# A change to a kernel

A Trainium2 kernel in raw Bass. Each change is traced through the code before it is run; then its result is given, and at the end why.

## The inputs

From the reference program:

~~~python
kernel_name = 'mk_gnn_ffn_d1_gnn_r8_fc1e0b'
~~~

The reference program's inputs, by name, type and shape:

~~~text
x: float32 [12500, 256]
src: int32 [200000]
dst: int32 [200000]
edge_weight: float32 [200000]
L0_gnn_c1_w1: float32 [256, 256]
L0_gnn_c1_b1: float32 [256]
L0_gnn_c1_w2: float32 [256, 256]
L0_gnn_c1_b2: float32 [256]
L0_gnn_c1_g: float32 [256]
L0_gnn_c1_b: float32 [256]
L0_gnn_bn1_g: float32 [256]
L0_gnn_bn1_b: float32 [256]
L0_gnn_c2_w1: float32 [256, 256]
L0_gnn_c2_b1: float32 [256]
L0_gnn_c2_w2: float32 [256, 256]
L0_gnn_c2_b2: float32 [256]
L0_gnn_c2_g: float32 [256]
L0_gnn_c2_b: float32 [256]
L0_gnn_bn2_g: float32 [256]
L0_gnn_bn2_b: float32 [256]
L0_ffn_Wr: float32 [256, 8]
L0_ffn_br: float32 [8]
L0_ffn_W1: float32 [8, 256, 256]
L0_ffn_b1: float32 [8, 256]
L0_ffn_g1: float32 [8, 256]
L0_ffn_be1: float32 [8, 256]
L0_ffn_m1: float32 [8, 256]
L0_ffn_v1: float32 [8, 256]
L0_ffn_W2: float32 [8, 256, 256]
L0_ffn_b2: float32 [8, 256]
L0_ffn_g2: float32 [8, 256]
L0_ffn_be2: float32 [8, 256]
L0_ffn_m2: float32 [8, 256]
L0_ffn_v2: float32 [8, 256]
L0_ffn_Wo: float32 [8, 256, 256]
L0_ffn_bo: float32 [8, 256]
~~~

## The kernel

This version passes the check below. Parts that the changes do not touch are left out, as marked.

~~~python
def build(nc, a, out):
    import math
    import concourse.bass as bass
    from concourse import mybir
    from contextlib import ExitStack
    fp32, f32r, i32 = mybir.dt.float32, mybir.dt.float32r, mybir.dt.int32
    ALU, ACT, AX = mybir.AluOpType, mybir.ActivationFunctionType, mybir.AxisListType
    P = 128
    N, C = a["x"].shape
    E = a["src"].shape[0]
    NX = a["L0_ffn_Wr"].shape[1]
    KC = C // P
    TPC = 4
    CH = TPC * P
    NCH = -(-N // CH)
    ET = -(-E // P)
    GT = 4
    GE = GT * P
    NG = -(-E // GE)
    GB = -(-NG // P)
    GW = GB * P
    TW = NG + NG % 2
    NB = -(-N // P)
# ... lines 24 to 29 left out
    USED = [[3, 2, 1, 0], [3, 2, 1, 0, 4]]
    RUNS = [(m, n, w, win) for w, runs in SHEETS for m, n, win in runs]
    SEGS, SHEET = [], []
# ... lines 33 to 40 left out
    SHEET_S = [sum(count for count, w in SHEET[:i]) for i in range(len(SHEET) + 1)]
    FGL = [SEG_G[SHEET_S[len(used)]] for used in USED]
    FG = FGL[1]
    FB = -(-FG // P)
    FR = [min(P, FG - b * P) for b in range(FB)]
    seg_of = [k for k, (n, w, win) in enumerate(SEGS) for _ in range(n)]
    SLOPE, FLOOR = 5, 15
# ... lines 48 to 73 left out
    def sem(name):
        return top.enter_context(nc.semaphore(name))
# ... lines 76 to 97 left out
    ZERO_Q = [q + 5 for q in HOT_Q]
# ... lines 99 to 113 left out
    with top:
        ident = sb(top, "ident", [P, P])
# ... lines 116 to 118 left out
        ones_row = sb(top, "ones_row", [1, P])
# ... lines 120 to 150 left out
        src_col = sb(edges, "src_col", [P, GT * TW], i32)
        rel_col = sb(edges, "rel_col", [P, GT * TW])
        ew_col = sb(edges, "ew_col", [P, GT * TW])
        base_row = sb(edges, "base_row", [1, GW], i32)
        lane = sb(edges, "lane", [P, P])
        far = sb(edges, "far", [1, 1], i32)
        seg_i = sb(edges, "seg_i", [1, len(SEGS)], i32)
        key_col = sb(edges, "key_col", [P, GT * FG])
        low_col = sb(edges, "low_col", [P, GT * FG])
# ... lines 160 to 165 left out
        def first_layer():
            with ExitStack() as s:
# ... lines 168 to 171 left out
                raw = {"src": in_agg(0, i32), "dst": in_agg(1, i32), "ew": in_agg(2)}
                src_f, dst_f = in_agg(3), in_agg(4)
                col_row, rel_row, past_row, key_row, high_row, low_row = (
                    agg[:, 1, i * FB * GE:(i + 1) * FB * GE].rearrange("p (b e) -> p b e", e=GE) for i in range(6))
                high_i = agg[:, 1, 6 * FB * GE:7 * FB * GE].bitcast(i32).rearrange("p (b e) -> p b e", e=GE)
# ... lines 177 to 180 left out
                past_c = sb(s, "past_c", [P, FB])
# ... lines 182 to 185 left out
                seg_row = sb(s, "seg_row", [1, FB * P])
                last_row, win_row = sb(s, "last_row", [1, FB * P]), sb(s, "win_row", [1, FB * P])
                seg_c, shift_c = sb(s, "seg_c", [P, 3 * FB]), sb(s, "shift_c", [P, FB])
                tile_min, window_f = sb(s, "tile_min", [P, FB * GT]), sb(s, "window_f", [P, FB * GT])
                window_i = sb(s, "window_i", [P, FB * GT], i32)
                group_min = sb(s, "group_min", [P, GB])
                group_max = sb(s, "group_max", [P, GB])
                span = sb(s, "span", [P, 1])
                limit = sb(s, "limit", [P, GB])
                base_i = sb(s, "base_i", [GB, P], i32)
                prow = [sb(s, f"prow{i}", [P, P]) for i in range(3)]
                brow = sb(s, "brow", [1, 2 * C])
                X = [sb(s, f"a_x{i}", [P, TPC, C]) for i in range(3)]
# ... lines 199 to 202 left out
                pT = [ps(s, f"a_pt{i}", [P, KC * CH]) for i in range(2)]
# ... lines 204 to 206 left out
                cent_a, cent_v = sem("a_cent_a"), sem("a_cent_v")
                turned, evac = sem("a_turned"), sem("a_evac")
                init, clear = sem("init"), sem("clear")
# ... lines 210 to 233 stand in the diff
                bounds = [(ready[c] + 1, (c + 1) * CH) for c in range(FRONT_C[0], NCH - 1) if ready[c] + 1 < NG]
                least_of_groups = [(FGL[0], bounds[0][0], 0)] + [
                    (lo, hi, node) for (lo, node), (hi, _) in zip(bounds, bounds[1:] + [(NG, N)]) if hi > lo]
                full_blocks, last_groups, last_edges = NG // P, E // GE - (NG // P) * P, E % GE
                n_index = 1 + bool(last_groups) + bool(last_edges)
                with nc.Block() as block:
                    @block.sync
                    def _(g):
                        def load(c):
# ... lines 243 to 245 left out
                            for j, k, r, d in rows(a["x"], c):
                                g.dma_start(X[c % 3][0:r, j:j + k, :], d).then_inc(rows_in[c % 3], 16)
# ... lines 248 to 261 left out
                    def _(g):
                        g.memset(ident[:, :], 0.0).then_inc(init, 1)
                        g.wait_ge(init, 1)
                        g.affine_select(out=ident[:, :], in_=ident[:, :], compare_op=ALU.not_equal, fill=1.0, base=0,
                                        pattern=[[-1, P]], channel_multiplier=1).then_inc(init, 1)
                        g.memset(eps_ln[:, :], LN_EPS).then_inc(init, 1)
                        g.memset(eps_ffn[:, :], FFN_EPS).then_inc(init, 1)
                        g.memset(wr_raw[:, :, :], 0.0).then_inc(init, 1)
                        g.memset(br_col[:, :], 0.0).then_inc(init, 1)
                        g.memset(ones_row[:, :], 1.0).then_inc(init, 1)
                        g.iota(lane[:, :], pattern=[[1, P]], base=0, channel_multiplier=0,
                               allow_small_or_imprecise_dtypes=True).then_inc(init, 1)
                        g.memset(one_col[:, :], 1.0).then_inc(init, 1)
                        g.memset(zero_col[:, :], 0.0).then_inc(init, 1)
# ... lines 276 to 284 left out
                        ins.then_inc(init, 1)
# ... lines 286 to 292 left out
                        g.wait_ge(clear, 3)
                        for n, dram, landed in (("src", a["src"], src_in), ("dst", a["dst"], dst_in),
                                                ("ew", a["edge_weight"], ew_in)):
                            lo = full_blocks * P * GE
                            g.dma_start(raw[n][:, 0:full_blocks, :],
                                        dram[0:lo].rearrange("(b p e) -> p b e", p=P, e=GE)).then_inc(landed, 16)
                            if last_groups:
                                g.dma_start(raw[n][0:last_groups, GB - 1, :],
                                            dram[lo:lo + last_groups * GE].rearrange("(p e) -> p e", e=GE)).then_inc(landed, 16)
                            if last_edges:
                                lo += last_groups * GE
                                g.dma_start(raw[n][last_groups:last_groups + 1, GB - 1, 0:last_edges],
                                            dram[lo:E].rearrange("(p e) -> p e", p=1)).then_inc(landed, 16)
                                if n == "dst":
                                    need = GE - last_edges
                                    g.dma_start(raw[n][last_groups:last_groups + 1, GB - 1, last_edges:GE],
                                                dram[E - need:E].rearrange("(p e) -> p e", p=1)).then_inc(landed, 16)
                        g.wait_ge(init, 6)
                        g.dma_start(bo_sb[:, :], a["L0_ffn_bo"]).then_inc(par_in, 16)
                        g.dma_start(br_col[0:NX, :], a["L0_ffn_br"].rearrange("(p n) -> p n", n=1)).then_inc(par_in, 16)
                        g.dma_start(wr_raw[:, :, 0:NX], a["L0_ffn_Wr"].rearrange("(k p) n -> p k n", p=P)).then_inc(par_in, 16)
                        for i, n in enumerate(conv_names):
                            g.dma_start(prow[2][KC * i:KC * (i + 1), :],
                                        a[n].rearrange("(m p) -> m p", p=P)).then_inc(par_in, 16)
                        for layer in range(2):
                            for i, n in enumerate(("g", "b", "be", "m", "v")):
# ... lines 319 to 324 stand in the diff
                        g.dma_start(w1[:, :, :], conv_weight("w1", 0)).then_inc(w1_in, 16)
                        for l in range(2):
                            g.dma_start(brow[0:1, l * C:(l + 1) * C],
                                        a[f"L0_gnn_c{l + 1}_b1"].rearrange("(p n) -> p n", p=1)).then_inc(bias_in, 16)
                        g.wait_ge(init, 4)
                        for i in range(NCH + 4):
                            c = i - 2
                            if 0 <= c < NCH:
                                g.wait_ge(turned, c + 1)
                                if c >= 2:
                                    g.wait_ge(prod, c - 1)
                                nn = nodes(c)
# ... lines 337 to 342 stand in the diff
                                if c >= 2:
                                    g.wait_ge(turned, c - 1)
                                for j, r in tiles(c)[0:TPC - 1]:
                                    ins = g.activation(Y[c % 2][0:r, j, :], X[c % 3][0:r, j, :], ACT.Identity,
# ... lines 347 to 356 left out
                            if c < NCH:
                                g.wait_ge(aggr, c + 1)
                                for j, k, r in groups(c):
                                    v = mv_of(c)[0:r, j:j + k, 1]
# ... lines 361 to 367 stand in the diff
                                g.wait_ge(idx, SEG)
# ... lines 369 to 392 stand in the diff
                            g.memset(raw[n][:, GB - 1, :], 0).then_inc(clear, 1)
                        for i in range(NCH + 4):
                            c = i - 1
                            if 0 <= c < NCH:
                                if c >= 2:
                                    g.wait_ge(turned, c - 1)
                                if len(tiles(c)) == TPC:
                                    j, r = tiles(c)[TPC - 1]
                                    g.tensor_scalar(Y[c % 2][0:r, j, :], X[c % 3][0:r, j, :], mv_of(c)[0:r, j, 0:1], None,
                                                    ALU.subtract).then_inc(cent_v, 1)
# ... lines 403 to 408 left out
                            if 0 <= c < NCH:
# ... lines 410 to 415 left out
                                for j, r in tiles(c):
                                    ins = g.scalar_tensor_tensor(
                                        H[c % 3][0:r, j, :], pH[c % 2][0:r, j, :], mv_of(c)[0:r, j, 1:2], b1_all[0][0:r, :],
                                        ALU.mult, ALU.add)
                                ins.then_inc(biased, 1)
                            c = i
                            if c < NCH:
                                g.wait_ge(rows_in[c % 3], dma_value(c, 3))
                                for j, r in tiles(c):
                                    ins = g.bn_stats(ST[c % 2][0:r, j, :], X[c % 3][0:r, j, :])
# ... lines 426 to 431 left out
                                for j, k, r in groups(c):
                                    ins = g.tensor_scalar(mv_of(c)[0:r, j:j + k, 2], mv_of(c)[0:r, j:j + k, 0], -1.0, None, ALU.mult)
                                ins.then_inc(minus, 1)
                            if i == 1:
                                flat = pH[1][:, :, :].rearrange("p j n -> p (j n)")
                                g.wait_ge(side_p, BIASES)
                                for l in range(2):
# ... lines 439 to 468 stand in the diff
                                                    flat[0:1, SEG_G[k]:SEG_G[k + m]].rearrange("o (m n) -> o m n", n=n), AX.X, ALU.min)
                                if FG < FB * P:
                                    g.tensor_copy(seg_row[:, FG:FB * P], flat[0:1, FG:FB * P])
                                g.tensor_copy(base_f[:, :], flat[0:GB, 0:P]).then_inc(idx, 1)
                                g.wait_ge(idx, GMIN)
                                for (m, n, w, win), k in zip(RUNS, RUN_S):
                                    g.tensor_copy(seg_row[:, SEG_G[k]:SEG_G[k + m]].rearrange("o (m n) -> o m n", n=n),
                                                  seg_min[:, k:k + m].unsqueeze(2).broadcast_to([1, m, n]))
                                g.tensor_copy(base_i[:, :], base_f[:, :])
# ... lines 478 to 530 stand in the diff
                                for layer in range(2):
                                    ins = g.tensor_reduce(least[:, 1 + layer:2 + layer], seg_min[:, 0:SHEET_S[len(USED[layer])]], AX.X, ALU.max)
                                ins.then_inc(late, 1)
                                g.wait_ge(late, 2)
                                g.tensor_tensor(under_row, least_row, base_r, ALU.subtract)
                                g.tensor_tensor(over_row, base_r, most_row, ALU.subtract)
                                for layer in range(2):
                                    v = least[:, 1 + layer:2 + layer]
                                    ins = g.tensor_scalar(v, v, float(W_SEG - FRONT_C[layer] * CH), None, ALU.add)
                                ins.then_inc(late, 1)
                                g.wait_ge(late, 3)
                                g.tensor_reduce(least[:, 0:1], under_row, AX.X, ALU.max)
                                g.tensor_reduce(least[:, 3:4], over_row, AX.X, ALU.max).then_inc(late, 1)
                                g.wait_ge(late, 4)
                                g.tensor_reduce(least[:, 4:5], least[:, 0:4], AX.X, ALU.max).then_inc(late, 1)
# ... lines 546 to 561 stand in the diff
                                    ins = g.tensor_copy(dst[:, :], pT[(i - 1) % 2][:, k * P:k * P + w])
                                ins.then_inc(par_v, 1)
                        g.wait_ge(base_ld, 16)
                        g.wait_ge(window_st, 16 * FB)
                        g.memset(base_i[0:1, 0:1], 0)
                    @block.tensor
                    def _(g):
                        g.wait_ge(init, 2)
                        for i in range(NCH + 4):
                            c = i - 2
                            if 0 <= c < NCH:
# ... lines 573 to 575 left out
                                if c >= 2:
                                    g.wait_ge(evac, c - 1)
                                if c + 1 == I_REL:
                                    g.wait_ge(idx, GMIN)
# ... lines 580 to 586 stand in the diff
                                    g.wait_ge(par_v, 1)
                                for j, r in tiles(c):
                                    for k in range(KC):
# ... lines 590 to 595 stand in the diff
                                if c == 0:
                                    g.wait_ge(w1_in, 16)
                                if c == 1:
# ... lines 599 to 606 left out
                            if i == 1:
                                flat = pH[1][:, :, :].rearrange("p j n -> p (j n)")
                                g.wait_ge(init, 7)
                                g.wait_ge(bias_in, 32)
# ... lines 611 to 662 stand in the diff
        F0 = [f * GT for f in FGL]
        NTL = [ET - f for f in F0]
        NQL = [NG - f for f in FGL]
# ... lines 666 to 672 left out
        far_sem = {n: sem(f"far_{n}") for n in ("idx", "gathered", "landed", "onehot", "sums", "added", "fixed", "split",
                                                "whole", "turned", "kept", "stored")}
# ... lines 675 to 691 left out
        def hot(layer, t):
            f, j = HOT_G[layer][t // GT], t % GT
            n, w, win = SEGS[seg_of[f]]
# ... lines 695 to 753 left out
        for layer in range(2):
            at = []
            for k in ADD_SEQ[layer]:
                i, j = SEG_AT[k]
                last = unit_at[layer][NB * (USED[layer].index(i) + 1) - 1]
# ... lines 759 to 766 left out
        for layer in range(2):
# ... lines 768 to 770 left out
            at, last = [], ZERO_Q[layer] + 3 - gap
            for c in seq:
                last = max(free[c], last + gap if last + gap < n_q - 4 else last)
# ... lines 774 to 789 left out
        def aggregate(layer):
            with ExitStack() as s:
# ... lines 792 to 840 left out
                def turns(g, start=None, window=None, tile=None, after=None, chunk=None):
# ... lines 842 to 857 left out
                with nc.Block() as block:
                    @block.sync
                    def _(g):
                        if layer == 0:
                            g.wait_ge(window_st, 16 * FB)
# ... lines 863 to 866 left out
                        def load(a):
# ... lines 868 to 870 left out
                            if hg == 0 and i in MADE[layer]:
                                last = made.index(SHEET_S[i + 1] - 1)
# ... lines 873 to 894 left out
                    def _(g):
                        def gather(t):
# ... lines 897 to 900 left out
                            g.indirect_dma_start(G[t % R], None, h_dram[layer], bass.IndirectOffsetOnAxis(
                                ap=src_col[:, col:col + 1], axis=0)).then_inc(ga[t % R], 16)
# ... lines 903 to 907 left out
                        def tile(q, j):
                            g.tensor_copy(far_idx[:, :], src_col[:, bass.ds(q + j * TW, 1)]).then_inc(far_sem["idx"], 1)
# ... lines 910 to 921 left out
                    def _(g):
                        def hot_products(t):
                            f, j, m, w, win = hot(layer, t)
# ... lines 925 to 1006 left out
                    def _(g):
                        def clear(m, part=0, parts=1):
# ... lines 1009 to 1046 left out
                        if layer == 0:
                            for k in range(KC):
                                g.activation(agg[:, k, 0:UPPER[0]], zero_col[:, :].broadcast_to([P, UPPER[0]]), ACT.Copy).then_inc(agg_set, 1)
# ... lines 1050 to 1110 left out
                    def _(g):
# ... lines 1112 to 1121 left out
                        def hot_rows(t):
                            f, j, m, w, win = hot(layer, t)
# ... lines 1124 to 1130 left out
                        def hot_add(t):
                            f, j, m, w, win = hot(layer, t)
# ... lines 1133 to 1150 left out
                        def seg_add(n):
# ... lines 1152 to 1159 left out
                            win = agg[:, :, bass.ds(base, w)]
# ... lines 1161 to 1201 left out
                        for q in range(NQ):
# ... lines 1203 to 1209 left out
                            win = agg[:, :, bass.ds(base, wide)]
# ... lines 1211 to 1249 left out
                        def tile(q, j):
# ... lines 1251 to 1256 left out
                            win = agg[:, :, bass.ds(base, P)]
# ... lines 1258 to 1968 left out
        def sb_right(name, shape, dt=fp32):
            return top.enter_context(nc.sbuf_tensor(name, shape, dt, side="right"))
# ... lines 1971 to 1997 left out
~~~

## The check

Each version is built for the chip and then run in the instruction-level simulator with its race detector on. The run must end, and the outputs must be finite and agree with the reference within bounds. A version can fail by a data race, a semaphore race, a deadlock, NaN or inf, wrong values, a read of memory that it has not written, or a refusal by the build. The simulator fills memory that was never written with NaN and refuses most reads of bytes that still belong to an earlier tile.

## Change 1, to the kernel above

~~~diff
--- before.py
+++ after.py
@@ -210,24 +210,22 @@
                 w1_in, bias_in, par_in = sem("w1_in"), sem("bias_in"), sem("par_in")
                 src_in, dst_in, ew_in = sem("src_in"), sem("dst_in"), sem("ew_in")
                 spread_v = sem("spread_v")
-                idx = sem("idx")
+                idx, edge, spans = sem("idx"), sem("edge"), sem("spans")
                 side_p = sem("side_p")
-                BIASES, MINS, SEG_COLS, SPANS, TURNS = 1, 2, 3, 4, 4
+                BIASES, MINS, SEG_COLS, TURNS = 1, 2, 3, 3
                 turn_a, par_v = sem("turn_a"), sem("par_v")
                 base_st, base_ld = sem("base_st"), sem("base_ld")
                 late = sem("late")
-                SRC, DST, MIN, MAX, HIGH_I, HIGH, LOW = range(1, 8)
-                REL = LOW + GB
-                GMIN = REL + 2
-                (SEG, SEGC, SHIFT, COL, WINDOW, WINDOW_I, TILE_REL, PAST, KEY_IN, PAST_C, KEY, WIDE, FAR_MAX, WIDE_MAX,
-                 SPAN) = range(GMIN + 1, GMIN + 16)
-                SPAN_ALL, FAR = SPAN + 1, SPAN + 3
+                (SRC, DST, HIGH, HIGH_N, LOW, REL, SHIFT, COL, WINDOW, WINDOW_I, TILE_REL, KEY_HIGH, PAST, KEY_IN, KEY) = range(1, 16)
+                MIN, TILE_MIN, MAX, HIGH_I, GMIN, SEG, SEGC, GMAX, PAST_C, WIDE, FAR_MAX, WIDE_MAX = range(1, 13)
+                SPAN, SPAN_ALL, FAR = 1, 2, 4
                 per = (KC * CH) // GE
                 turns = [(what, list(range(lo, min(lo + per, GB))))
                          for lo in range(0, GB, per) for what in ("src", "ew", "dst")] + [("front", [b]) for b in range(FB)]
                 NT = len(turns)
-                I_INDEX, I_REL, I_SEG, I_BASE, I_TURN = 5, 6, 7, 8, 9
-                I_PAR = I_TURN + NT
+                I_INDEX, I_REL, I_SEG, I_TURN = 5, 6, 7, 8
+                I_BASE, I_PAR = I_TURN + NT, I_TURN + NT + 1
+                SPANS = TURNS + NT + 1
                 assert I_PAR < NCH
                 def mv_of(c):
                     return ln1[:, c * TPC:(c + 1) * TPC, :]
@@ -319,6 +317,44 @@
                                 w = NX * KC
                                 g.dma_start(prow[layer][w * i:w * (i + 1), :],
                                             a[f"L0_ffn_{n}{layer + 1}"].rearrange("e (m p) -> (e m) p", p=P)).then_inc(par_in, 16)
+                        low, last, win = (seg_c[:, n * FB:(n + 1) * FB] for n in range(3))
+                        by_tile = [v.rearrange("p b (j e) -> p (b j) e", e=P) for v in (rel_row, col_row)]
+                        g.wait_ge(src_in, 16 * n_index)
+                        g.tensor_copy(src_f[:, :, :], raw["src"][:, :, :]).then_inc(edge, 1)
+                        g.wait_ge(dst_in, 16 * (n_index + bool(last_edges)))
+                        g.tensor_copy(dst_f[:, :, :], raw["dst"][:, :, :]).then_inc(edge, 1)
+                        g.wait_ge(idx, HIGH_I)
+                        g.tensor_copy(high_row, high_i).then_inc(edge, 1)
+                        g.wait_ge(edge, HIGH)
+                        g.tensor_scalar(low_row, high_row, float(P), None, ALU.mult).then_inc(edge, 1)
+                        g.wait_ge(edge, HIGH_N)
+                        g.tensor_tensor(low_row, low_row, src_f[:, 0:FB, :], ALU.subtract).then_inc(edge, 1)
+                        g.wait_ge(idx, MAX)
+                        g.tensor_tensor(dst_f[:, :, :], dst_f[:, :, :], group_min[:, :].unsqueeze(2).broadcast_to([P, GB, GE]),
+                                        ALU.subtract).then_inc(edge, 1)
+                        g.wait_ge(idx, SEGC)
+                        g.tensor_tensor(shift_c[:, :], group_min[:, 0:FB], low, ALU.subtract).then_inc(edge, 1)
+                        g.wait_ge(edge, SHIFT)
+                        g.tensor_tensor(col_row[:, :, :], dst_f[:, 0:FB, :], shift_c[:, :].unsqueeze(2).broadcast_to([P, FB, GE]),
+                                        ALU.add).then_inc(edge, 1)
+                        for b in range(FB):
+                            ins = g.tensor_scalar(window_f[:, b * GT:(b + 1) * GT], tile_min[:, b * GT:(b + 1) * GT],
+                                                  low[:, b:b + 1], last[:, b:b + 1], ALU.subtract, ALU.min)
+                        ins.then_inc(edge, 1)
+                        g.wait_ge(edge, WINDOW)
+                        g.tensor_copy(window_i[:, :], window_f[:, :]).then_inc(edge, 1)
+                        g.tensor_tensor(by_tile[0], by_tile[1], window_f[:, :].unsqueeze(2).broadcast_to([P, FB * GT, P]),
+                                        ALU.subtract).then_inc(edge, 1)
+                        for b in range(FB):
+                            ins = g.tensor_scalar(key_row[:, b, :], high_row[:, b, :], win[:, b:b + 1], None, ALU.mult)
+                        ins.then_inc(edge, 1)
+                        g.wait_ge(edge, KEY_HIGH)
+                        for b in range(FB):
+                            ins = g.tensor_scalar(past_row[:, b, :], rel_row[:, b, :], win[:, b:b + 1], -65536.0, ALU.is_ge, ALU.mult)
+                        ins.then_inc(edge, 1)
+                        g.tensor_tensor(key_row, key_row, rel_row[:, :, :], ALU.add).then_inc(edge, 1)
+                        g.wait_ge(edge, KEY_IN)
+                        g.tensor_tensor(key_row, key_row, past_row, ALU.add).then_inc(edge, 1)
                     N_PAR = 3 + len(conv_names) + 10
                     @block.scalar
                     def _(g):
@@ -337,6 +373,24 @@
                                 g.activation(YT[c % 2][:, :, 0:nn],
                                              pT[c % 2][:, :].rearrange("p (k n) -> p k n", k=KC)[:, :, 0:nn],
                                              ACT.Copy).then_inc(evac, 1)
+                            if I_TURN <= i < I_TURN + NT:
+                                what, bs = turns[i - I_TURN]
+                                dstbuf = {"src": src_col, "ew": ew_col, "dst": rel_col, "front": None}[what]
+                                g.wait_ge(side_p, TURNS + i - I_TURN + 1)
+                                if what == "front":
+                                    b, r = bs[0], FR[bs[0]]
+                                    for n, x in enumerate((key_col, low_col)):
+                                        ins = g.activation(
+                                            x[:, :].rearrange("p (j f) -> p j f", f=FG)[:, :, b * P:b * P + r],
+                                            pT[(i - 1) % 2][:, n * GE:(n + 1) * GE].rearrange("p (j f) -> p j f", f=P)[:, :, 0:r],
+                                            ACT.Copy)
+                                    bs = []
+                                for n, gb in enumerate(bs):
+                                    ins = g.activation(
+                                        dstbuf[:, :].rearrange("p (j q) -> p j q", q=TW)[:, :, gb * P:min((gb + 1) * P, TW)],
+                                        pT[(i - 1) % 2][:, n * GE:(n + 1) * GE].rearrange("p (j q) -> p j q", q=P)[
+                                            :, :, 0:min(P, TW - gb * P)], ACT.Copy)
+                                ins.then_inc(turn_a, 1)
                             c = i - 1
                             if 0 <= c < NCH:
                                 g.wait_ge(minus, c + 1)
@@ -361,7 +415,7 @@
                                     ins = g.activation(v, v, ACT.Sqrt, bias=eps_ln[0:r, :])
                                 ins.then_inc(sd, 1)
                             if i == I_BASE:
-                                g.wait_ge(idx, WINDOW_I)
+                                g.wait_ge(edge, WINDOW_I)
                                 for b, r in enumerate(FR):
                                     g.dma_start(window_dram[b * P:b * P + r, :], window_i[0:r, b * GT:(b + 1) * GT]).then_inc(window_st, 16)
                             if i == I_SEG:
@@ -369,24 +423,6 @@
                                 g.dma_start(base_dram, base_i[:, :]).then_inc(base_st, 16)
                                 g.wait_ge(base_st, 16)
                                 g.dma_start(base_row[:, :], base_dram.rearrange("(o b) p -> o (b p)", o=1)).then_inc(base_ld, 16)
-                            if I_TURN <= i < I_TURN + NT:
-                                what, bs = turns[i - I_TURN]
-                                dstbuf = {"src": src_col, "ew": ew_col, "dst": rel_col, "front": None}[what]
-                                g.wait_ge(side_p, TURNS + i - I_TURN + 1)
-                                if what == "front":
-                                    b, r = bs[0], FR[bs[0]]
-                                    for n, x in enumerate((key_col, low_col)):
-                                        ins = g.activation(
-                                            x[:, :].rearrange("p (j f) -> p j f", f=FG)[:, :, b * P:b * P + r],
-                                            pT[(i - 1) % 2][:, n * GE:(n + 1) * GE].rearrange("p (j f) -> p j f", f=P)[:, :, 0:r],
-                                            ACT.Copy)
-                                    bs = []
-                                for n, gb in enumerate(bs):
-                                    ins = g.activation(
-                                        dstbuf[:, :].rearrange("p (j q) -> p j q", q=TW)[:, :, gb * P:min((gb + 1) * P, TW)],
-                                        pT[(i - 1) % 2][:, n * GE:(n + 1) * GE].rearrange("p (j q) -> p j q", q=P)[
-                                            :, :, 0:min(P, TW - gb * P)], ACT.Copy)
-                                ins.then_inc(turn_a, 1)
                     @block.vector
                     def _(g):
                         for n in ("src", "dst", "ew"):
@@ -439,30 +475,34 @@
                                     ins = g.tensor_copy(b1_all[l][:, :], flat[:, l * C:(l + 1) * C])
                                 ins.then_inc(spread_v, 1)
                             if i == I_INDEX:
-                                g.wait_ge(clear, 3)
-                                g.wait_ge(src_in, 16 * n_index)
-                                g.tensor_copy(src_f[:, :, :], raw["src"][:, :, :]).then_inc(idx, 1)
-                                g.wait_ge(dst_in, 16 * (n_index + bool(last_edges)))
-                                g.tensor_copy(dst_f[:, :, :], raw["dst"][:, :, :]).then_inc(idx, 1)
-                                g.wait_ge(idx, DST)
+                                g.wait_ge(edge, DST)
                                 g.tensor_reduce(group_min[:, :], dst_f[:, :, :], AX.X, ALU.min).then_inc(idx, 1)
-                                g.tensor_reduce(group_max[:, :], dst_f[:, :, :], AX.X, ALU.max)
                                 g.tensor_reduce(tile_min[:, :], dst_f[:, 0:FB, :].rearrange("p b (j e) -> p (b j) e", e=P), AX.X,
                                                 ALU.min).then_inc(idx, 1)
+                                g.tensor_reduce(group_max[:, :], dst_f[:, :, :], AX.X, ALU.max).then_inc(idx, 1)
                                 g.tensor_single_scalar(high_i, raw["src"][:, 0:FB, :], P.bit_length() - 1,
                                                        ALU.arith_shift_right).then_inc(idx, 1)
-                                g.wait_ge(idx, HIGH_I)
-                                g.tensor_copy(high_row, high_i).then_inc(idx, 1)
-                                g.wait_ge(idx, HIGH)
-                                g.scalar_tensor_tensor(low_row, high_row, float(P), src_f[:, 0:FB, :], ALU.mult,
-                                                       ALU.subtract).then_inc(idx, 1)
+                            if i == I_TURN + NT // 2:
+                                g.tensor_tensor(group_max[:, :], group_max[:, :], group_min[:, :], ALU.subtract).then_inc(idx, 1)
+                                g.wait_ge(edge, PAST)
+                                g.tensor_reduce(past_c[:, :], past_row, AX.X, ALU.min).then_inc(idx, 1)
+                                g.wait_ge(init, 11)
+                                g.wait_ge(idx, GMAX)
+                                g.scalar_tensor_tensor(limit[:, :], group_max[:, :], float(SLOPE), limit[:, :], ALU.mult,
+                                                       ALU.is_ge).then_inc(idx, 1)
+                                g.wait_ge(idx, WIDE)
+                                for b, r in enumerate(FR):
+                                    ins = g.scalar_tensor_tensor(group_max[0:r, b:b + 1], past_c[0:r, b:b + 1], -P / 65536.0,
+                                                                 group_max[0:r, b:b + 1], ALU.mult, ALU.max)
+                                ins.then_inc(idx, 1)
+                                g.wait_ge(idx, FAR_MAX)
+                                g.scalar_tensor_tensor(group_max[:, :], limit[:, :], float(P), group_max[:, :],
+                                                       ALU.mult, ALU.max).then_inc(idx, 1)
+                            if i == I_BASE - 1:
+                                g.wait_ge(idx, WIDE_MAX)
+                                g.tensor_reduce(span[:, :], group_max[:, :], AX.X, ALU.max).then_inc(spans, 1)
                             if i == I_REL:
                                 flat = pT[(i - 1) % 2]
-                                g.wait_ge(idx, MAX)
-                                for e in range(GB):
-                                    g.tensor_scalar(dst_f[:, e, :], dst_f[:, e, :], group_min[:, e:e + 1], None,
-                                                    ALU.subtract).then_inc(idx, 1)
-                                g.tensor_tensor(group_max[:, :], group_max[:, :], group_min[:, :], ALU.subtract).then_inc(idx, 1)
                                 g.wait_ge(side_p, MINS)
                                 for (m, n, w, win), k in zip(RUNS, RUN_S):
                                     g.tensor_reduce(seg_min[:, k:k + m],
@@ -478,53 +518,12 @@
                                 g.tensor_copy(seg_i[:, :], seg_min[:, :]).then_inc(idx, 1)
                             if i == I_SEG:
                                 flat = pT[(i - 1) % 2]
-                                low, last, win = (seg_c[:, n * FB:(n + 1) * FB] for n in range(3))
-                                by_tile = [v.rearrange("p b (j e) -> p (b j) e", e=P) for v in (rel_row, col_row)]
                                 g.wait_ge(side_p, SEG_COLS)
                                 g.tensor_copy(seg_c[:, :], flat[:, 0:3 * FB]).then_inc(idx, 1)
-                                g.wait_ge(idx, SEGC)
-                                g.tensor_tensor(shift_c[:, :], group_min[:, 0:FB], low, ALU.subtract).then_inc(idx, 1)
-                                g.wait_ge(idx, SHIFT)
-                                for b in range(FB):
-                                    ins = g.tensor_scalar(col_row[:, b, :], dst_f[:, b, :], shift_c[:, b:b + 1], None, ALU.add)
-                                ins.then_inc(idx, 1)
-                                for b in range(FB):
-                                    ins = g.tensor_scalar(window_f[:, b * GT:(b + 1) * GT], tile_min[:, b * GT:(b + 1) * GT],
-                                                          low[:, b:b + 1], last[:, b:b + 1], ALU.subtract, ALU.min)
-                                ins.then_inc(idx, 1)
-                                g.wait_ge(idx, WINDOW)
-                                g.tensor_copy(window_i[:, :], window_f[:, :]).then_inc(idx, 1)
-                                g.tensor_tensor(by_tile[0], by_tile[1], window_f[:, :].unsqueeze(2).broadcast_to([P, FB * GT, P]),
-                                                ALU.subtract).then_inc(idx, 1)
-                                g.wait_ge(idx, TILE_REL)
-                                for b in range(FB):
-                                    ins = g.tensor_scalar(past_row[:, b, :], rel_row[:, b, :], win[:, b:b + 1], None, ALU.is_ge)
-                                ins.then_inc(idx, 1)
-                                for b in range(FB):
-                                    ins = g.scalar_tensor_tensor(key_row[:, b, :], high_row[:, b, :], win[:, b:b + 1], rel_row[:, b, :],
-                                                                 ALU.mult, ALU.add)
-                                ins.then_inc(idx, 1)
-                                g.wait_ge(idx, KEY_IN)
-                                g.tensor_reduce(past_c[:, :], past_row, AX.X, ALU.max).then_inc(idx, 1)
-                                g.scalar_tensor_tensor(key_row, past_row, -65536.0, key_row, ALU.mult, ALU.add).then_inc(idx, 1)
-                                g.wait_ge(idx, KEY)
-                                g.wait_ge(init, 11)
-                                g.scalar_tensor_tensor(limit[:, :], group_max[:, :], float(SLOPE), limit[:, :], ALU.mult,
-                                                       ALU.is_ge).then_inc(idx, 1)
-                                g.wait_ge(idx, WIDE)
-                                for b, r in enumerate(FR):
-                                    ins = g.scalar_tensor_tensor(group_max[0:r, b:b + 1], past_c[0:r, b:b + 1], float(P),
-                                                                 group_max[0:r, b:b + 1], ALU.mult, ALU.max)
-                                ins.then_inc(idx, 1)
-                                g.wait_ge(idx, FAR_MAX)
-                                g.scalar_tensor_tensor(group_max[:, :], limit[:, :], float(P), group_max[:, :],
-                                                       ALU.mult, ALU.max).then_inc(idx, 1)
-                                g.wait_ge(idx, WIDE_MAX)
-                                g.tensor_reduce(span[:, :], group_max[:, :], AX.X, ALU.max).then_inc(idx, 1)
                             if i == I_BASE:
                                 flat = pT[(i - 1) % 2]
                                 g.wait_ge(side_p, SPANS)
-                                g.tensor_reduce(span[0:1, :], flat[0:1, 0:P], AX.X, ALU.max).then_inc(idx, 1)
+                                g.tensor_reduce(span[0:1, :], flat[0:1, 0:P], AX.X, ALU.max).then_inc(spans, 1)
                                 g.wait_ge(late, 1)
                                 g.wait_ge(base_ld, 16)
                                 g.tensor_copy(base_r, base_row[:, :])
@@ -546,16 +545,16 @@
                                 g.wait_ge(late, 5)
                                 g.tensor_scalar(least[:, 5:6], least[:, 4:5], 0.0, float(P), ALU.is_gt, ALU.mult).then_inc(late, 1)
                                 g.wait_ge(late, 6)
-                                g.wait_ge(idx, SPAN_ALL)
+                                g.wait_ge(spans, SPAN_ALL)
                                 g.tensor_tensor(span[0:1, :], span[0:1, :], least[:, 5:6], ALU.max).then_inc(late, 1)
                                 g.wait_ge(late, 7)
                                 g.tensor_scalar(least[:, 6:7], span[0:1, :], float(P), float(P), ALU.is_ge, ALU.mult).then_inc(late, 1)
                                 g.wait_ge(late, 8)
                                 g.tensor_tensor(span[0:1, :], span[0:1, :], least[:, 6:7], ALU.add).then_inc(late, 1)
                                 g.wait_ge(late, 9)
-                                g.tensor_copy(far[:, :], span[0:1, :]).then_inc(idx, 1)
-                                g.wait_ge(idx, SPAN_ALL + 1)
-                                g.tensor_single_scalar(far[:, :], far[:, :], P.bit_length() - 1, ALU.arith_shift_right).then_inc(idx, 1)
+                                g.tensor_copy(far[:, :], span[0:1, :]).then_inc(spans, 1)
+                                g.wait_ge(spans, SPAN_ALL + 1)
+                                g.tensor_single_scalar(far[:, :], far[:, :], P.bit_length() - 1, ALU.arith_shift_right).then_inc(spans, 1)
                             if i == I_PAR:
                                 g.wait_ge(side_p, TURNS + NT + 1)
                                 for k, (dst, w) in enumerate(((ffn_p[0], 5 * NX * KC), (ffn_p[1], 5 * NX * KC), (conv_p, 10 * KC))):
@@ -580,7 +579,7 @@
                                 if c + 1 == I_SEG:
                                     g.wait_ge(idx, SEGC)
                                 if c + 1 == I_BASE:
-                                    g.wait_ge(idx, SPAN_ALL)
+                                    g.wait_ge(spans, SPAN_ALL)
                                 if I_TURN <= c + 1 < I_TURN + NT:
                                     g.wait_ge(turn_a, c + 1 - I_TURN + 1)
                                 if c + 1 == I_PAR:
@@ -590,6 +589,51 @@
                                         ins = g.transpose(pT[b][:, k * CH + j * P:k * CH + j * P + r],
                                                           Y[b][0:r, j, k * P:(k + 1) * P], ident[0:r, 0:r])
                                 ins.then_inc(turned, 1)
+                            side = pT[(i - 1) % 2]
+                            if i == I_REL:
+                                g.wait_ge(evac, i - 2)
+                                g.wait_ge(idx, MIN)
+                                for b in range(1, FB):
+                                    g.transpose(side[0:1, b * P:(b + 1) * P], group_min[:, b:b + 1], ident[:, :])
+                                g.transpose(side[0:GB, 0:P], group_min[:, :], ident[:, :]).then_inc(side_p, 1)
+                            if i == I_SEG:
+                                g.wait_ge(evac, i - 2)
+                                g.wait_ge(idx, SEG)
+                                g.wait_ge(init, 11)
+                                for n, row in enumerate((seg_row, last_row, win_row)):
+                                    for b in range(FB):
+                                        ins = g.matmul(side[:, n * FB + b:n * FB + b + 1], row[:, b * P:(b + 1) * P], ones_row[:, 0:1],
+                                                       start=True, stop=True)
+                                ins.then_inc(side_p, 1)
+                            if i == I_BASE:
+                                g.wait_ge(evac, i - 2)
+                                g.wait_ge(spans, SPAN)
+                                g.transpose(side[0:1, 0:P], span[:, :], ident[:, :]).then_inc(side_p, 1)
+                            if I_TURN <= i < I_TURN + NT:
+                                what, bs = turns[i - I_TURN]
+                                srcbuf = {"src": src_f, "ew": raw["ew"], "dst": dst_f, "front": None}[what]
+                                g.wait_ge(evac, i - 2)
+                                if what == "ew":
+                                    g.wait_ge(ew_in, 16 * n_index)
+                                g.wait_ge(edge, KEY if what == "front" else REL)
+                                if what == "front":
+                                    b, r = bs[0], FR[bs[0]]
+                                    for n, row in enumerate((key_row, low_row)):
+                                        for j in range(GT):
+                                            ins = g.transpose(side[:, (n * GT + j) * P:(n * GT + j) * P + r],
+                                                              row[0:r, b, j * P:(j + 1) * P], ident[0:r, 0:r])
+                                    bs = []
+                                for n, gb in enumerate(bs):
+                                    for j in range(GT):
+                                        ins = g.transpose(side[:, (n * GT + j) * P:(n * GT + j + 1) * P],
+                                                          srcbuf[:, gb, j * P:(j + 1) * P], ident[:, :])
+                                ins.then_inc(side_p, 1)
+                            if i == I_PAR:
+                                g.wait_ge(evac, i - 2)
+                                g.wait_ge(par_in, 16 * N_PAR)
+                                for k, w in enumerate((5 * NX * KC, 5 * NX * KC, 10 * KC)):
+                                    ins = g.transpose(side[:, k * P:k * P + w], prow[k][0:w, :], ident[0:w, 0:w])
+                                ins.then_inc(side_p, 1)
                             c = i - 3
                             if 0 <= c < NCH:
                                 g.wait_ge(evac, c + 1)
@@ -611,52 +655,6 @@
                                 for l in range(2):
                                     ins = g.matmul(flat[:, l * C:(l + 1) * C], ones_row[:, :], brow[0:1, l * C:(l + 1) * C],
                                                    start=True, stop=True)
-                                ins.then_inc(side_p, 1)
-                            side = pT[(i - 1) % 2]
-                            if i == I_REL:
-                                g.wait_ge(evac, i - 2)
-                                g.wait_ge(idx, MIN)
-                                for b in range(1, FB):
-                                    g.transpose(side[0:1, b * P:(b + 1) * P], group_min[:, b:b + 1], ident[:, :])
-                                g.transpose(side[0:GB, 0:P], group_min[:, :], ident[:, :]).then_inc(side_p, 1)
-                            if i == I_SEG:
-                                g.wait_ge(evac, i - 2)
-                                g.wait_ge(idx, SEG)
-                                g.wait_ge(init, 11)
-                                for n, row in enumerate((seg_row, last_row, win_row)):
-                                    for b in range(FB):
-                                        ins = g.matmul(side[:, n * FB + b:n * FB + b + 1], row[:, b * P:(b + 1) * P], ones_row[:, 0:1],
-                                                       start=True, stop=True)
-                                ins.then_inc(side_p, 1)
-                            if i == I_BASE:
-                                g.wait_ge(evac, i - 2)
-                                g.wait_ge(idx, SPAN)
-                                g.transpose(side[0:1, 0:P], span[:, :], ident[:, :]).then_inc(side_p, 1)
-                            if I_TURN <= i < I_TURN + NT:
-                                what, bs = turns[i - I_TURN]
-                                srcbuf = {"src": src_f, "ew": raw["ew"], "dst": dst_f, "front": None}[what]
-                                g.wait_ge(evac, i - 2)
-                                if what == "ew":
-                                    g.wait_ge(ew_in, 16 * n_index)
-                                if what == "front":
-                                    g.wait_ge(idx, KEY)
-                                if what == "front":
-                                    b, r = bs[0], FR[bs[0]]
-                                    for n, row in enumerate((key_row, low_row)):
-                                        for j in range(GT):
-                                            ins = g.transpose(side[:, (n * GT + j) * P:(n * GT + j) * P + r],
-                                                              row[0:r, b, j * P:(j + 1) * P], ident[0:r, 0:r])
-                                    bs = []
-                                for n, gb in enumerate(bs):
-                                    for j in range(GT):
-                                        ins = g.transpose(side[:, (n * GT + j) * P:(n * GT + j + 1) * P],
-                                                          srcbuf[:, gb, j * P:(j + 1) * P], ident[:, :])
-                                ins.then_inc(side_p, 1)
-                            if i == I_PAR:
-                                g.wait_ge(evac, i - 2)
-                                g.wait_ge(par_in, 16 * N_PAR)
-                                for k, w in enumerate((5 * NX * KC, 5 * NX * KC, 10 * KC)):
-                                    ins = g.transpose(side[:, k * P:k * P + w], prow[k][0:w, :], ident[0:w, 0:w])
                                 ins.then_inc(side_p, 1)
         R, RO = 16, 12
         RG, ROG, AG = R // GT, RO // GT, 2
~~~

### Trace

1. The diff, in order.
- Names: `edge` and `spans` are new semaphores; the `idx` values are renumbered; `TURNS` goes 4 to 3; `I_TURN` = 8, `I_BASE` = 8+NT, `I_PAR` = 9+NT, `SPANS` = TURNS+NT+1.
- GpSimd: takes over the edge arithmetic on `src_f`, `dst_f`, `high_row`, `low_row`, `shift_c`, `col_row`, `window_f`, `window_i`, `rel_row`, `key_row`, `past_row`.
- Scalar: the turn evacuation moves up, before the `c = i - 1` work; the window DMA waits on `edge`.
- Vector: `I_INDEX` shrinks to reductions and the shift; a block is added at `I_TURN + NT // 2` and one at `I_BASE - 1`; `I_REL` and `I_SEG` shrink; `span` and `far` count on `spans`.
- Tensor: the wait before reusing the base bank becomes `spans`; the `side` block moves ahead of the `c = i - 3` products.

2. `edge` values. Names run SRC 1, DST 2, HIGH 3, HIGH_N 4, LOW 5, REL 6, SHIFT 7, COL 8, WINDOW 9, WINDOW_I 10, TILE_REL 11, KEY_HIGH 12, PAST 13, KEY_IN 14, KEY 15. The GpSimd increments in code order are: src copy 1, dst copy 2, high copy 3, multiply 4, subtract 5, dst subtract 6, shift 7, col 8, window_f 9, window_i 10, by_tile 11, key multiply 12, past 13, key add 14, key add past 15. All 15 agree.

3. `idx` values. Vector at i=5 gives MIN 1, TILE_MIN 2, MAX 3, HIGH_I 4. At i=6 `base_f` gives GMIN 5 and `seg_i` gives SEG 6. At i=7 `seg_c` gives SEGC 7. The mid-turn block gives 8 (GMAX), 9 (PAST_C), 10 (WIDE), 11 (FAR_MAX), 12 (WIDE_MAX). These agree. `past_c` is read after `wait_ge(idx, WIDE)`, which is above PAST_C.

4. Does dropping vector's `clear` and `src_in` waits expose `raw["src"]`? GpSimd has waited `clear` 3 and `src_in` 16*n_index before its `edge` increments, and vector waits `edge` DST before its shift. The ordering is transitive.

5. Does GpSimd overwrite `dst_f` while vector reduces it? The in-place subtract follows `wait_ge(idx, MAX)` = 3, and all three reductions are counted at 1, 2 and 3. Its own copy of `dst_f` is covered by `wait_ge(edge, HIGH)`. `shift_c` is read after `edge` SHIFT, `window_f` after WINDOW, `rel_row` after KEY_HIGH (12, above TILE_REL 11), and `key_row` plus `past_row` after KEY_IN (14). Every operand is in SBUF, so the ban on GpSimd touching PSUM is respected.

6. Values. `past_row` holds -65536 or 0; its minimum times -P/65536 gives P or 0, equal to the old maximum of 0/1 times P. `high*win + rel - 65536` is the same integer sum, and `high*P - src` is unchanged.

7. Can the new waits form a cycle? GpSimd waits `idx` HIGH_I (vector i=5) and SEGC (vector i=7). Vector's SEGC needs tensor's side at i=7, which needs `idx` SEG from vector i=6. Front turns wait `edge` KEY, which needs nothing later than SEGC. Tensor at `I_BASE` waits `spans` 1, posted by vector at `I_BASE - 1`, which needs at most products of tensor's iteration `I_BASE - 1`. The side's `evac` wait at i is i-2, the same value the products of `c = i - 3` wait for. No cycle appears.

8. `spans` counts: span reduce 1, span over partition 0 gives 2 = SPAN_ALL, far copy 3, shift 4 = FAR. Tensor reuses the base bank after 2, when vector has read it. No waiter on FAR is printed.

9. `side_p` counts on tensor: BIASES at i=1 gives 1, `I_REL` 2, `I_SEG` 3, the turns 4 to 3+NT, `I_BASE` 4+NT, `I_PAR` 5+NT. Scalar's turn wait `TURNS + i - I_TURN + 1` is 4 at the first turn and 3+NT at the last, correct. Vector's base wait `SPANS` = 4+NT is correct.

10. Is the vector wait at `I_PAR` also right? The unchanged line is `g.wait_ge(side_p, TURNS + NT + 1)`. In the old numbering it was 4+NT+1 = 5+NT with base at 4, so it named the parameter transposes. Now it is 3+NT+1 = 4+NT, the value posted by the `I_BASE` transpose one iteration earlier. Vector itself passed that value at `I_BASE`, so the wait adds nothing. For NT = 5, vector waits for 9 while the parameter transposes post 10.

11. What follows it: `g.tensor_copy(dst[:, :], pT[(i - 1) % 2][:, k * P:k * P + w])` reads the PSUM banks that tensor writes with `g.transpose(side[:, k * P:k * P + w], prow[k][0:w, :], ident[0:w, 0:w])`. Two engines work on one bank × quadrant, and the Trainium skill's PSUM page states that hardware neither arbitrates nor stalls there.

12. Could another wait close it? Scalar's sqrt at this iteration depends on `turned` i-1, which tensor posts before its side block. `evac` is no later. Only `prod` comes after the side transposes, since the products moved behind them. If vector's bias step at i used chunk i-3 it would wait `prod` i-2, and matmuls complete in program order, which would cover the read. The lines naming that chunk (403 to 408) are left out. The loops run to `NCH + 4`, while the printed tensor stages need only i-3 and scalar's i-2; the spare trip fits a vector stage at i-4. That stage waits `prod` i-3, posted in tensor's previous iteration, and orders nothing here.

13. Tensor's parameter transposes also wait for `par_in` 16 * N_PAR; printed vector lines do not wait for that either. After the copies, `par_v` protects only the next overwrite, not this read.

14. Scalar's moved evacuation waits for its own side value and fills `turn_a` in order; tensor's `turn_a` waits at c+1 still match. The window DMA waits `edge` 10. Both hold.

15. Weighing: the counters, arithmetic and cycle checks close. The one count that fails is the parameter wait, low by one after `TURNS` dropped while the base transpose moved behind the turns. With the bias stage at i-4, the vector copies of `pT` and the tensor transposes into it have nothing between them, so a data race on PSUM is forecast. Wrong parameters would be the consequence, but the detector should meet the unordered pair first. The remaining doubt is the unprinted chunk offset.

Verdict before the run: it fails with a data race (chance of passing: 14 in 100).

### Result

The version failed with a data race.

~~~text
PsumBankConflict: PSUM bank conflict (core 0): DVE READ(a_pt0) and the earlier PE WRITE(a_pt0) both use PSUM bank 0, partitions 0-31, and nothing orders them: the earlier instruction is PE instruction #317 and engine DVE is only synchronized with PE instructions through #307.
Prior Instruction I-1745 :  PE Matmult out=[dt.float32@a_pt0_set+128:[[1024, 128], [1, 80]]] in=[dt.float32@ident_set:[[128, 80], [1, 80]], dt.float32@prow1_set:[[128, 80], [1, 128]]] start_tensor_calc=True stop_tensor_calc=True is_transpose=True tile_size=(128, 128) tile_position=(0, 0) 
Current Instruction I-1118 : DVE TensorCopy wait:S[side_p]>=12 out=[dt.float32@ffn_p0_set:[[80, 128], [1, 80]]] in=[dt.float32@a_pt0_set:[[1024, 128], [1, 80]]] 
~~~

## Trying a fix

Step 10 found this fault. `S[side_p]>=12` is `TURNS + NT + 1` with `TURNS` 3 and NT 8, the `SPANS` value. DVE's `ffn_p0` copy needs PE's `prow` transposes into `a_pt0`, which post 13. Naming `SPANS + 1` supplies that count.

~~~diff
--- before.py
+++ after.py
@@ -557,5 +557,5 @@
                                 g.tensor_single_scalar(far[:, :], far[:, :], P.bit_length() - 1, ALU.arith_shift_right).then_inc(spans, 1)
                             if i == I_PAR:
-                                g.wait_ge(side_p, TURNS + NT + 1)
+                                g.wait_ge(side_p, SPANS + 1)
                                 for k, (dst, w) in enumerate(((ffn_p[0], 5 * NX * KC), (ffn_p[1], 5 * NX * KC), (conv_p, 10 * KC))):
                                     ins = g.tensor_copy(dst[:, :], pT[(i - 1) % 2][:, k * P:k * P + w])
~~~

The wait now reaches 13, the increment on the last parameter transpose, so PE's earlier writes to the bank are complete before DVE reads it. That transpose needs only `par_in`, `evac` and counts from earlier trips, none of which waits on this copy, so no cycle is seen. The scalar turn waits and the `SPANS` wait already match. The remaining risk is a second race in the moved GpSimd arithmetic or in left-out lines, hidden by this stop. Chance of passing: 88 in 100.

The patched version passed the check.

The run confirms that waiting for `SPANS + 1` cures the fault: the copies now start after the last parameter transpose, and the check met no second fault in the moved arithmetic. The patch keeps the whole change and restores the order that the old count gave. The one overlap it removes is the racing one. The check runs in a simulator, and the patched version was not run on a chip.

## Why change 1 failed

The rule is the one that the Trainium skill's PSUM page gives: two engines may not use one bank × quadrant at once, so a reader has to wait for the writer's own count or for one that is posted only after the write is complete. The increment sits on the last of the three parameter transposes and covers the earlier two, because the TensorE page has matmuls complete in program order.

Before the change the same line was right: base posted 4, the turns ended at 4 + NT, and `TURNS + NT + 1` was the next count. A chip can be harmed by a collision error, wrong data or a read before the write.

The trace in hindsight. The forecast was right. Step 10 decided it: "Now it is 3+NT+1 = 4+NT, the value posted by the `I_BASE` transpose". Its "For NT = 5" was only an example, since the kernel has eight turns.

Step 12 rested on left-out lines: it guessed a vector stage at i-4 waiting `prod` i-3. The message settles that no other wait covers #317. The limit of #307 likely fits the guess: with KC = 2 and full tiles, eight `Y` transposes and the `k` = 0 parameter transpose stand between #307 and #317, so #307 is likely the last product of the previous iteration.

To carry over. When a change renumbers a shared counting semaphore and reorders its producers, recount every wait on it, unchanged lines included, against the increment that it must at least reach.
